# A change to a kernel

A Trainium2 kernel in raw Bass. Each change is traced through the code before it is run; then its result is given, and at the end why.

## The inputs

From the reference program:

~~~python
kernel_name = 'mk_adaln_d1_jaxref_r8_e8f9ed'
~~~

The reference program's inputs, by name, type and shape:

~~~text
L0_attn_x: float32 [8, 256, 128]
L0_attn_W_qkv: float32 [384, 128]
L0_attn_W_o: float32 [128, 128]
L0_ffn_W1: float32 [128, 512]
L0_ffn_b1: float32 [512]
L0_ffn_W2: float32 [512, 128]
L0_ffn_b2: float32 [128]
L0_ffn_ln_gamma: float32 [128]
L0_ffn_ln_beta: float32 [128]
L0_ffn_Wr: float32 [128, 8]
L0_ffn_br: float32 [8]
L0_c: float32 [8, 128]
L0_wmod: float32 [128, 768]
~~~

## The kernel

This version passes the check below. Parts that the changes do not touch are left out, as marked.

~~~python
from contextlib import ExitStack
import math
import numpy as np
import concourse.bass as bass
from concourse import mybir
F32 = mybir.dt.float32
BF16 = mybir.dt.bfloat16
F16 = mybir.dt.float16
U32 = mybir.dt.uint32
ALU = mybir.AluOpType
ACT = mybir.ActivationFunctionType
AX = mybir.AxisListType
P = 128
B, S, D = 8, 256, 128
NH, HD = 16, 8
NBLK = S // P
FF = 512
NC = FF // P
NE = 8
G = 4
HG = NH // G
# ... lines 22 to 27 left out
E_LAG = 5
AT_N1, AT_T, AT_QK, AT_SPLIT, AT_V = -10, -8, -7, -6, -5
AT_NMT = G
AT_OT, AT_Y = E_LAG + G + 1, E_LAG + G + 2
NBITS = 31
# ... lines 33 to 35 left out
K_STAT = int(P * FF * 0.1 / 2)
K_B1 = int(FF * 0.1 / 2)
K_B2 = int(D * 0.1 / 2)
SIGNS_STEP, VEC_STEP, ROWS_STEP, SIZE_STEP, BIAS_STEP, WO_STEP = 0, 0, 1, 26, 31, 7
T_END = AT_Y + G * (B - 1) + 1
LN1_AT = {1: 3, 4: 4, 8: 5, 12: 6, 16: 7}
# ... lines 42 to 48 stand in the diff
B1_COLS = P * NC - 2 * NC
MSQ_COLS = 4 * (NE + 1)
FFN_STEP = E_LAG + B * G
# ... lines 52 to 56 left out
NF = 4
assert len(SLOT) == NBITS and SLOT[-1] < W1_STEP
# ... lines 59 to 71 stand in the diff
        def sb(name, shape, dt=F32):
            return ctx.enter_context(nc.sbuf_tensor(name, shape, dt))
        def sem(name):
            return ctx.enter_context(nc.semaphore(name))
        x_all = sb("x_all", [P, B, NBLK, D])
# ... lines 77 to 83 stand in the diff
        woTg = sb("woTg", [P, B, D])
        w1_sb = sb("w1_sb", [P, FF])
# ... lines 86 to 92 stand in the diff
        br_bc = sb("br_bc", [P, NE])
        vecs = sb("vecs", [NC + 3, P])
# ... lines 95 to 100 left out
        c_in = sb("c_in", [B, D])
# ... lines 102 to 106 left out
        rows_bc = sb("rows_bc", [P, B, 2, D])
# ... lines 108 to 112 left out
        n1 = sb("n1", [P, 2, NBLK, D])
# ... lines 114 to 123 left out
        U = sb("U", [P, 2, S])
        rden = sb("rden", [P, NBLK, 2 * HG])
# ... lines 126 to 136 stand in the diff
        h2T = sb("h2T", [P, 2, 4 * P])
        sq2 = sb("sq", [P, 2, 4 * P])
        mean3 = sb("mean3", [P, 4])
        msq3 = sb("msq3", [P, 4])
        ve3 = sb("ve3", [P, 4 * NPAIR])
        rs3 = sb("rs3", [P, 4 * NPAIR])
        row_t = sb("row_t", [B, 2, D])
# ... lines 144 to 150 left out
        pr = sb("pr", [P, 2, 2, 4])
        hid = sb("hid", [P, 2, NC, 4 * P])
        yt = sb("yt", [P, 2, 4, D])
        ob = sb("ob", [P, 2, 4, D])
        b2t = sb("b2t", [P, D])
# ... lines 156 to 159 left out
        yt_flat = yt.rearrange("p a i d -> p (a i d)")
        ahead = [t[:, 0].rearrange("p h t -> p (h t)").bitcast(F32).rearrange("p (c t) -> p c t", c=NC) for t in (Qs, Ks)]
        wqkv_in = yt_flat[:, 0:3 * D].rearrange("p (j d) -> p j d", j=3)
        wo_in = yt_flat[:, 3 * D:4 * D]
        wmod_sb = ob.rearrange("p a i d -> p (a i d)")[:, 0:6 * D]
        rows = row_t
        rowt = n2[0:B, 0:2, :]
        beta_w = n2[:, 2, :]
        b1a = b1_bc
# ... lines 169 to 175 stand in the diff
                 "ln_stat", "var_done", "ln_rstd", "neg_mean", "n1_done", "t_done", "h1_done", "qk_done", "v_done", "v_out",
                 "hi_done", "res_done", "mid_done", "split_done", "s_done", "max_done", "nmT_done", "nm_split", "nmr_done", "nm_self",
                 "e_done", "exp_done", "sel_done", "pv_done", "u_done", "ut_done",
                 "rd_done", "a_done", "at_done", "at_out", "y_done", "x2_done", "rows_out",
                 "wog_done", "cand_done", "m_dve", "m_act",
                 "tot_done", "cond_done", "ln2_stat", "ln2_rstd", "n2_done", "gate_in", "gb_in", "sq_done", "sq_sum", "ln3_var", "ln3_rstd",
                 "h2T_psum", "h2T_done", "lg_psum", "lg_read", "logit_done", "ex_done", "ex_read",
                 "f1_done", "raw_act", "raw_dve", "f2_done", "gelu_done", "y_read", "ob_done", "pert_done", "b1p_done",
# ... lines 184 to 186 left out
        stack_in = [sem(f"stack_in{i}") for i in range(ROTS)]
        const_in = [sem(f"const_in{i}") for i in range(ROTS)]
# ... lines 189 to 198 stand in the diff
            k = t - offset
            return k // G if k % G == 0 and 0 <= k // G < B else None
        def lagged(t, lag):
            k = t - lag
            return (k // G, k % G, k) if 0 <= k < B * G else (None, None, None)
# ... lines 204 to 213 left out
        ACT_SETS = {name: k + 1 for k, name in enumerate(("c_e", "cols", "wrg", "beta", "cb", "cg"))}
        @block.sync
        def _(sp):
# ... lines 217 to 219 left out
            def block_in(k):
                sp.dma_start(x_all[:, k], x[k].rearrange("(i p) d -> p i d", p=P)).then_inc(x_in[k], 16)
            block_in(0)
            sp.dma_start(c_in[:, :], c).then_inc(q["c_in"], 16)
# ... lines 224 to 231 stand in the diff
            sp.dma_start(vecs[0:NC, :], b1.rearrange("(c p) -> c p", p=P)).then_inc(q["vec_in"], 16)
            for r, vec in enumerate((b2, gamma, beta)):
# ... lines 234 to 242 left out
            def gate_rows():
                sp.wait_ge(q["rows_out"], 16)
                sp.dma_start(rows_bc[:, :, 0, :], rows_dram[:, 0, :].partition_broadcast(P)).then_inc(q["gate_in"], 16)
            def last_rows():
                sp.dma_start(rows_bc[:, :, 1, :], rows_dram[:, 1, :].partition_broadcast(P)).then_inc(q["gb_in"], 16)
# ... lines 248 to 258 left out
            def stack(b):
                if b >= ROTS:
                    sp.wait_ge(q["e_done"], 3 * G * (b - ROTS + 1))
                if b == 0:
                    sp.wait_ge(q["q0_written"], 16)
                for g, hs in enumerate((slice(0, HG), slice(HG, NH)) if b == 0 else (slice(0, NH),)):
                    for stack_t, first, turn in ((Qs, 0, 0), (Ks, NPART, P * S)):
                        part = parts_dram[b, first:first + NPART].rearrange("s (d h) t -> (s d) (h t)", d=HD)
                        three = bass.AP(tensor=part.tensor, offset=part.offset + hs.start * S,
# ... lines 268 to 272 left out
            def max_rows(b):
                sp.wait_ge(q["nmr_done"], b + 1)
# ... lines 275 to 283 stand in the diff
            write_parts(1)
            fixed_rows(1)
# ... lines 286 to 302 left out
            sp.dma_start(w1_sb[:, :], w1).then_inc(q["w1_in"], 16)
            sp.dma_start(w2_sb[:, :, :], w2.rearrange("(c p) d -> p c d", p=P)).then_inc(q["w2_in"], 16)
# ... lines 305 to 310 left out
            thresholds()
            max_rows(B - 1)
# ... lines 313 to 324 stand in the diff
            gp.memset(cand[:, :].bitcast(F32), 2.0 - 2.0 ** -23).then_inc(q["cand_done"], 1)
            gp.memset(mask5[:, 0:HG, :], 0.0).then_inc(q["pool_set"], 1)
# ... lines 327 to 330 left out
            gp.memset(wrg[:, NE:NE + 1], 1.0 / D).then_inc(q["pool_set"], 1)
            own = [0]
            def rstd(n0, n1_, k):
                gp.wait_ge(q["ln_stat"], k)
                gp.tensor_scalar(ve1[:, n0:n1_], mv1[:, n0:n1_, 1], EPS, None, op0=ALU.add).then_inc(q["pool_self"], 1)
                gp.tensor_scalar(nm1[:, n0:n1_], mv1[:, n0:n1_, 0], -1.0, None, op0=ALU.mult).then_inc(q["neg_mean"], 1)
# ... lines 337 to 339 left out
            def normal(b):
# ... lines 341 to 344 left out
                for i in range(NBLK):
                    k = 2 * b + i
                    last = gp.tensor_scalar(n1[:, b % 2, i, :], x_all[:, b, i, :], nm1[:, k:k + 1], rs1[:, k:k + 1],
# ... lines 348 to 357 left out
            def gate(b):
# ... lines 359 to 361 left out
                gp.tensor_tensor(woTg[:, b, :], woT[:, :], rows_bc[:, b, 0, :], op=ALU.mult).then_inc(q["wog_done"], 1)
            def deviation(ready, batches, ve, mv, rs, done):
# ... lines 364 to 366 left out
                gp.tensor_scalar(ve[:, ks], mv[:, ks, 1], EPS, None, op0=ALU.add).then_inc(q["pool_self"], 1)
# ... lines 368 to 371 left out
            def second_normal(b):
                gp.wait_ge(q["ln2_rstd"], b + 1)
                for i in range(NBLK):
                    k = NBLK * b + i
                    last = gp.tensor_scalar(n2[:, k, :], x_all[:, b, i, :], mv1[:, k, 0:1], rs1[:, k:k + 1],
                                            op0=ALU.subtract, op1=ALU.mult)
                last.then_inc(q["n2_done"], 1)
            def router_ln(p):
                gp.wait_ge(q["ln3_var"], p + 1)
                gp.tensor_tensor(rs3[:, 4 * p:4 * p + 4], ve3[:, 4 * p:4 * p + 4], mhalf[:, 0:4], op=ALU.pow).then_inc(q["ln3_rstd"], 1)
# ... lines 382 to 402 left out
            for t in range(T_END):
# ... lines 404 to 419 left out
                b = batch_at(t, AT_SPLIT)
                if b is not None:
# ... lines 422 to 435 stand in the diff
                if p >= 2:
                    router_ln(p)
                c_exp(p)
        @block.scalar
        def _(act):
# ... lines 441 to 443 left out
            act.activation(c_e[:, :], psQ[:, 0:B], ACT.Exp, scale=-1.0).then_inc(q["act_set"], 1)
            def scaled(b):
                act.wait_ge(q["t_done"], b + 1)
                if b >= 2:
                    act.wait_ge(q["v_done"], b - 1)
                if b == 0:
                    act.wait_ge(q["dve_set"], SETS["modT"])
                act.activation(h1T[:, b % 2], psQ[:, 0:S], ACT.Identity, scale=modT[:, 1, b:b + 1],
                               bias=modT[:, 0, b:b + 1]).then_inc(q["h1_done"], 1)
# ... lines 453 to 460 left out
            def value_copy(b):
                act.wait_ge(q["v_done"], b + 1)
                if b == 0:
                    act.wait_ge(q["pool_set"], POOL_SETS)
                if b >= 4:
                    act.wait_ge(q["pv_done"], G * (b - 3))
                act.activation(Vx[:, b % 4, :, :, 0:HD],
                               psQ[:, 0:S].rearrange("p (i h d) -> p i h d", i=NBLK, h=NH),
                               ACT.Copy).then_inc(q["v_out"], 1)
            def first_parts():
                act.wait_ge(q["q0_done"], 1)
                act.activation(part8[:, 0, 0], psQ[:, 0:S], ACT.Copy).then_inc(q["q0_hi"], 1)
                act.wait_ge(q["qk_done"], 1)
                act.activation(part8[:, 0, 3], psS[1][:, 0:S], ACT.Copy).then_inc(q["hi_done"], 1)
                act.wait_ge(q["q0_res"], 1)
                act.activation(part8[:, 0, 1], resid[:, 0], ACT.Copy).then_inc(q["q0_mid"], 1)
                act.wait_ge(q["res_done"], 1)
                act.activation(part8[:, 0, 4], resid[:, 1], ACT.Copy).then_inc(q["mid_done"], 1)
# ... lines 479 to 487 left out
            def at_copy(b):
                act.wait_ge(q["at_done"], b + 1)
# ... lines 490 to 505 stand in the diff
                    act.wait_ge(q["f1_done"], 4 * (F1_ORDER.index(2 * p - 3) + 1))
                    act.wait_ge(q["lg_psum"], p - 1)
                    act.wait_ge(q["sq_done"], p - 1)
                for k in range(2):
                    b = 2 * p + k
                    act.activation(h2T[:, p % 2, S * k:S * (k + 1)], (psE[1] if p >= 2 else psQ)[:, S * k:S * (k + 1)], ACT.Identity,
                                   scale=mod2T[:, 1, b:b + 1], bias=mod2T[:, 0, b:b + 1]).then_inc(q["h2T_done"], 1)
            def gelus(n, chunks=range(NC)):
                p, w = n // 2, n % 2
                for ch in chunks:
                    if n == 0 and ch == 0:
                        act.wait_ge(q["raw_act"], NC)
                    elif n == 2 and ch == 0:
                        act.wait_ge(q["raw_dve"], NC)
                    elif n in F1_LATE:
                        act.wait_ge(q["f1_done"], 4 * F1_ORDER.index(n) + ch + 1)
                    if ch == 0 and n in F1_LATE[2:]:
                        act.wait_ge(q["f2_done"], F1_LATE[F1_LATE.index(n) - 2] + 1)
                    if n == 1 and ch == 0:
                        act.wait_ge(q["b1p_done"], 1)
                    bias = b1p[:, ch:ch + 1] if w else cols[:, ch:ch + 1]
                    source = psF[ch][:, :] if n in F1_LATE else hid_of(n)[:, ch, :]
                    act.activation(hid_of(n)[:, ch, :], source, ACT.Gelu_apprx_tanh, bias=bias).then_inc(q["gelu_done"], 1)
            def vector_columns():
                act.wait_ge(q["pe_set"], 7)
                act.activation(cols[:, :], psO[:, 0:NC + 3], ACT.Copy).then_inc(q["act_set"], 1)
                act.wait_ge(q["act_set"], ACT_SETS["cols"])
                act.activation(wrg[:, 0:NE], wr_sb[:, :], ACT.Copy, scale=cols[:, NC + 1:NC + 2]).then_inc(q["act_set"], 1)
                act.activation(woTg[:, 0, :], cols[:, NC + 2:NC + 3].broadcast_to([P, P]), ACT.Copy).then_inc(q["act_set"], 1)
            def other_modulation():
                act.wait_ge(q["pe_set"], 6)
# ... lines 537 to 561 stand in the diff
                    if b >= 2:
                        act.wait_ge(mrow_in[b % 2], 16 * (b // 2))
                    act.activation(nmT[:, b % 2, :], psO[0:2 * NH, 0:S], ACT.Copy).then_inc(q["nmr_done"], 1)
                b = batch_at(t - 1, AT_T)
                if b is not None:
                    scaled(b)
# ... lines 568 to 571 left out
                if b is not None:
                    value_copy(b)
# ... lines 574 to 589 left out
                if b is not None:
# ... lines 591 to 593 left out
                    act.activation(U[:, e % 2], psO[:, 0:S], ACT.Copy).then_inc(q["u_done"], 1)
# ... lines 595 to 605 left out
        def _(pe):
            mm = nc.tensor.matmul
            tr = nc.tensor.transpose
            ones4 = ones_b[:, :].unsqueeze(1).broadcast_to([P, HG, P])
            def spare(k):
                for _ in range(k):
                    mm(psU.rearrange("p (a k) -> p a k", a=HG), ones_b[:, :], ones4, start=True, stop=True)
# ... lines 613 to 627 left out
            def vectors():
                pe.wait_ge(q["vec_in"], 16 * 6)
                pe.wait_ge(q["dve_set"], SETS["wo"])
                tr(psO[:, 0:NC + 3], vecs[:, :], ident[0:NC + 3, 0:NC + 3]).then_inc(q["pe_set"], 1)
            def router_sums():
# ... lines 633 to 635 left out
                mm(psO[:, NE:2 * NE], woTg[:, 0, :], wr_sb[:, :], start=True, stop=True).then_inc(q["pe_set"], 1)
            def s_unit(t, j):
# ... lines 638 to 640 left out
                u, r, bank = 3 * m + j, ROT(b), psS[(3 * m + j) % 2]
# ... lines 642 to 666 left out
            def e_unit(t, j):
# ... lines 668 to 670 left out
                u, r, bank = 3 * e + j, ROT(b), psE[(3 * e + j) % 2]
# ... lines 672 to 722 left out
            def claim_x(reader):
                if free_x[0]:
                    pe.wait_ge(*free_x[0])
                free_x[0] = reader
            def c_pe_h(p):
# ... lines 728 to 732 left out
                else:
                    pe.wait_ge(q["exp_done"], 3 * G * B)
# ... lines 735 to 748 left out
            def f1_ahead(n, ch):
                bank = {(2, 1): psS[0], (2, 2): psS[1]}.get((n, ch), psQ)
# ... lines 751 to 756 left out
                elif ch < 3:
                    pe.wait_ge(q["max_done"], 3 * G * B)
                else:
                    pe.wait_ge(q["raw_dve"], 1)
                mm(bank[:, :], w1_sb[:, ch * P:(ch + 1) * P], h2T[:, n // 2], start=True, stop=True).then_inc(q["f1_done"], 1)
            def f1(n, chunks=range(NC)):
# ... lines 763 to 768 left out
                for ch in chunks:
                    if n != F1_LATE[0]:
                        pe.wait_ge(q["gelu_done"], 4 * F1_LATE[F1_LATE.index(n) - 1] + ch + 1)
                    elif ch < 3:
                        pe.wait_ge(q["raw_dve"], ch + 2)
                    else:
                        pe.wait_ge(q["exp_done"], 3 * G * B)
                    mm(psF[ch][:, :], wt[:, ch * P:(ch + 1) * P], h2T[:, p % 2], start=True, stop=True).then_inc(q["f1_done"], 1)
            def f2(n):
                p, w = n // 2, n % 2
                wt, bank = (w2p, psU) if w else (w2_sb, psO)
                if p:
                    pe.wait_ge(q["y_read"], n - 1)
                if n == 1:
                    pe.wait_ge(q["pert_done"], 2)
                    pe.wait_ge(q["x2_done"], B)
                if n == 0:
# ... lines 786 to 795 stand in the diff
                last.then_inc(q["f2_done"], 1)
# ... lines 797 to 810 stand in the diff
                    pe.wait_ge(q["dve_set"], SETS["silu"])
                else:
                    pe.wait_ge(q["v_out"], b)
                for i in range(NBLK):
                    last = tr(psQ[:, i * P:(i + 1) * P], n1[:, b % 2, i, :], ident[:, :])
                last.then_inc(q["t_done"], 1)
            def projected(b):
                pe.wait_ge(q["h1_done"], b + 1)
                if b == 0:
                    pe.wait_ge(q["dve_set"], SETS["wk"])
                for a in range(2):
                    bank = psS[1][:, 0:S] if a and b == 0 else psQ[:, a * S:(a + 1) * S]
                    last = mm(bank, wqkT[:, a, :], h1T[:, b % 2], start=True, stop=True)
                    if a == 0 and b == 0:
                        last.then_inc(q["q0_done"], 1)
                last.then_inc(q["qk_done"], 1)
            def values(b):
                pe.wait_ge(q["res_done"], b + 1)
                if b == 0:
                    pe.wait_ge(q["dve_set"], SETS["wv"])
                for i in range(NBLK):
                    last = mm(psQ[:, i * P:(i + 1) * P], h1T[:, b % 2, i * P:(i + 1) * P], wvT[:, :], start=True, stop=True)
                last.then_inc(q["v_done"], 1)
            turned(0)
            spare(1)
            projected(0)
            pe.wait_ge(q["wo_in"], 16)
# ... lines 838 to 856 stand in the diff
                e_unit(t, 0)
                e_unit(t, 1)
                b = batch_at(t, AT_NMT)
                if b is not None:
# ... lines 861 to 863 left out
                    if t > E_LAG + 1:
                        pe.wait_ge(q["u_done"], min(t - E_LAG - 1, B * G))
                    for i in range(NBLK):
                        last = mm(psO[0:2 * NH, i * P:(i + 1) * P], nmHL[:, b % 2, i, :], mask5[:, HG, :], start=True, stop=True)
                    last.then_inc(q["nmT_done"], 1)
                if t == 0:
                    s_unit(t, 1)
                    spare(2)
                if n is not None and t < E_LAG:
                    total(n)
                    spare(2)
# ... lines 875 to 894 left out
                if b is not None:
                    claim_x((q["at_out"], b + 1))
                    pe.wait_ge(q["a_done"], G // 2 * (b + 1))
# ... lines 898 to 930 left out
                if t == BIAS_STEP:
                    pe.wait_ge(q["b2m_done"], 1)
                    claim_x((q["rank_read"], 1))
                    mm(psX[:, 0:2 * P], ones_b[:, :], b2m.rearrange("p a d -> p (a d)"), start=True, stop=True).then_inc(q["b2rank"], 1)
# ... lines 935 to 954 left out
        def _(v):
            ve = nc.vector
            own = [0]
            def then_self(inst):
                own[0] += 1
                inst.then_inc(q["dve_self"], 1)
                v.wait_ge(q["dve_self"], own[0])
            def absolute(dst, src):
                return ve.tensor_scalar(dst.bitcast(U32), src.bitcast(U32), 0x7FFFFFFF, None, op0=ALU.bitwise_and)
            def ln1(b):
                v.wait_ge(x_in[b], 16)
                for i in range(NBLK):
                    last = ve.bn_stats(st1[:, 2 * b + i, :], x_all[:, b, i, :])
                then_self(last)
# ... lines 969 to 989 stand in the diff
            ve.tensor_scalar(ve1[:, 0:NBLK], mv1[:, 0:NBLK, 1], EPS, None, op0=ALU.add).then_inc(q["var_done"], 1)
            ve.tensor_scalar(nm1[:, 0:NBLK], mv1[:, 0:NBLK, 0], -1.0, None, op0=ALU.mult).then_inc(q["neg_mean"], 1)
            v.wait_ge(q["act_set"], 1)
            ds(ve.tensor_scalar(c_e[:, :], c_e[:, :], 1.0, None, op0=ALU.add))
# ... lines 994 to 996 left out
            ds(ve.tensor_tensor(c_s[:, :], psQ[:, 0:B], c_e[:, :], op=ALU.mult))
            v.wait_ge(q["neg_mean"], 1)
            v.wait_ge(q["ln_rstd"], 1)
            for i in range(NBLK):
                last = ve.tensor_scalar(n1[:, 0, i, :], x_all[:, 0, i, :], nm1[:, i:i + 1], rs1[:, i:i + 1],
                                        op0=ALU.add, op1=ALU.mult)
# ... lines 1003 to 1005 left out
            ds(ve.tensor_scalar(modT[:, 1, :], psE[0][:, B:2 * B], 1.0, None, op0=ALU.add))
            ds(ve.tensor_scalar(wqkT[:, 0, :].rearrange("p (d h) -> p h d", d=HD),
                                psS[0][:, 0:P].rearrange("p (h d) -> p h d", h=NH), float(HD) ** -0.5, None, op0=ALU.mult))
            ds(ve.tensor_copy(wqkT[:, 1, :].rearrange("p (d h) -> p h d", d=HD),
                              psS[0][:, P:2 * P].rearrange("p (h d) -> p h d", h=NH)))
            ds(ve.tensor_copy(wvT[:, :], psS[0][:, 2 * P:3 * P]))
            ln1(1)
            def first_split():
                v.wait_ge(q["q0_hi"], 1)
                ve.tensor_tensor(resid[:, 0], psQ[:, 0:S], part8[:, 0, 0], op=ALU.subtract).then_inc(q["q0_res"], 1)
                v.wait_ge(q["hi_done"], 1)
                ve.tensor_tensor(resid[:, 1], psS[1][:, 0:S], part8[:, 0, 3], op=ALU.subtract).then_inc(q["res_done"], 1)
                v.wait_ge(q["q0_mid"], 1)
                ve.tensor_tensor(part8[:, 0, 2], resid[:, 0], part8[:, 0, 1], op=ALU.subtract).then_inc(q["q0_split"], 1)
                v.wait_ge(q["mid_done"], 1)
                ve.tensor_tensor(part8[:, 0, 5], resid[:, 1], part8[:, 0, 4], op=ALU.subtract).then_inc(q["split_done"], 1)
            pg = psE[1][0:B, :].rearrange("b (r d) -> b r d", r=4)
            def gate_sizes():
                v.wait_ge(q["pe_set"], 5)
                ds(absolute(rows[:, :, :], pg[:, 0:4:3, :]))
                v.wait_ge(q["dve_set"], SETS["absg"])
                ds(ve.tensor_scalar(rows[:, :, :], rows[:, :, :], 0.25, None, op0=ALU.max))
            def gate_signs():
                ds(ve.tensor_scalar(rowt[:, :, :], pg[:, 0:4:3, :], 0.0, -2.0, op0=ALU.is_lt, op1=ALU.mult))
                v.wait_ge(q["dve_set"], SETS["sgn"])
                ds(ve.scalar_tensor_tensor(rows[:, :, :], rowt[:, :, :], 1.0, rows[:, :, :], op0=ALU.add, op1=ALU.mult))
            def router_constants():
                v.wait_ge(q["pe_set"], 8)
                ds(ve.tensor_copy(gsum[:, 0:NE], psO[:, 0:NE]))
                ds(ve.tensor_tensor(gsum[:, NE:2 * NE], psO[:, NE:2 * NE], br_bc[:, :], op=ALU.add))
                v.wait_ge(q["pool_set"], POOL_SETS)
            def dve_counts(n):
# ... lines 1038 to 1049 stand in the diff
                v.wait_ge(q["cond_done"], n + 1)
                ve.scalar_tensor_tensor((cand if flip else cur)[:, :], cand[:, :], flip, bits_x, op0=ALU.bitwise_xor,
                                        op1=ALU.bitwise_or).then_inc(q["cand_done"], 1)
            def maxima(t, j):
# ... lines 1054 to 1057 left out
                bank = psS[(3 * m + j) % 2]
                if j == 0:
                    ve.tensor_reduce(nmax[:, b % 2, 0, HG * g:HG * (g + 1)], bank.rearrange("p (h k) -> p h k", h=HG),
                                     axis=AX.X, op=ALU.max, negate=True).then_inc(q["max_done"], 1)
                else:
                    h = HG * g + 2 * (j - 1)
                    ve.tensor_reduce(nmax[:, b % 2, 1, h:h + 2], bank.rearrange("p (h k) -> p h k", h=2),
                                     axis=AX.X, op=ALU.max, negate=True).then_inc(q["max_done"], 1)
            def split_maxima(b):
# ... lines 1067 to 1071 left out
                v.wait_ge(q["max_done"], 3 * G * (b + 1))
# ... lines 1073 to 1083 left out
            def squares(p):
# ... lines 1085 to 1087 left out
                ve.tensor_tensor(sq2[:, p % 2], h2T[:, p % 2], h2T[:, p % 2], op=ALU.mult).then_inc(q["sq_done"], 1)
# ... lines 1089 to 1100 left out
            def router_logits(p):
# ... lines 1102 to 1104 left out
                then_self(ve.tensor_tensor(lg[:, :, :], lg[:, :, :], e8(rs3[:, 4 * p:4 * p + 4]), op=ALU.mult))
                then_self(ve.tensor_tensor(lg[:, :, :], lg[:, :, :], g8(gsum[:, NE:2 * NE]), op=ALU.add))
                then_self(ve.tensor_reduce(lmax[:, :], lg[:, :, :], axis=AX.X, op=ALU.max))
                ve.tensor_tensor(lg[:, :, :], lg[:, :, :], e8(lmax[:, :]), op=ALU.subtract).then_inc(q["logit_done"], 1)
            def router_weights(p):
                v.wait_ge(q["ex_done"], p + 1)
                ve.tensor_reduce(esum[:, :], ex[:, :, :], axis=AX.X, op=ALU.add)
                then_self(ve.tensor_reduce(esum1[:, :], ex[:, :, 1:NE], axis=AX.X, op=ALU.add))
                then_self(ve.reciprocal(esum[:, :], esum[:, :]))
                ve.tensor_tensor(pr[:, p % 2, 0, :], ex[:, :, 0], esum[:, :], op=ALU.mult)
                ve.tensor_tensor(pr[:, p % 2, 1, :], esum1[:, :], esum[:, :], op=ALU.mult).then_inc(q["ex_read"], 1)
                v.wait_ge(q["ex_read"], p + 1)
                if p:
                    v.wait_ge(q["ob_done"], p)
                for w in range(2):
                    last = ve.tensor_tensor(yt[:, w], (b2p_bc if w else b2_bc)[:, :].unsqueeze(1).broadcast_to([P, 4, D]),
                                            pr[:, p % 2, w, :].unsqueeze(2).broadcast_to([P, 4, D]), op=ALU.mult)
                then_self(last)
# ... lines 1123 to 1154 stand in the diff
                then_self(absolute(a, w))
                v.wait_ge(q["cand_done"], NBITS + 1)
                v.wait_ge(q["thr_in"], 16)
                then_self(ve.tensor_scalar(t0, a, top.bitcast(F32), None, op0=ALU.is_ge))
                then_self(ve.scalar_tensor_tensor(t1, a, bot.bitcast(F32), t0, op0=ALU.is_le, op1=ALU.is_gt))
                then_self(ve.tensor_tensor(t1, t1, t0, op=ALU.subtract))
            def perturb(w, dst):
                then_self(ve.scalar_tensor_tensor(dst, w, 0.8, msk[:, 1], op0=ALU.mult, op1=ALU.mult))
                ve.tensor_tensor(dst, dst, w, op=ALU.add).then_inc(q["pert_done"], 1)
            def tiers(low, high, w, dst, tmp, k, done, turn):
                then_self(ve.tensor_scalar(tmp, high, float(k - 1), None, op0=ALU.is_le))
                ve.scalar_tensor_tensor(dst, low, float(k - 1), tmp, op0=ALU.is_le, op1=ALU.is_gt).then_inc(q["rank_read"], 1)
                v.wait_ge(q["rank_read"], turn)
                then_self(ve.tensor_tensor(dst, dst, tmp, op=ALU.subtract))
                then_self(ve.scalar_tensor_tensor(dst, w, 0.8, dst, op0=ALU.mult, op1=ALU.mult))
                ve.tensor_tensor(dst, dst, w, op=ALU.add).then_inc(q[done], 1)
            def bias_sizes():
                v.wait_ge(q["bc_in"], 32)
                v.wait_ge(q["act_set"], ACT_SETS["cols"])
                absolute(colsa[:, :], cols[:, :])
                absolute(b1a[:, :], b1_bc[:, :]).then_inc(q["b1abs_done"], 1)
            def bias_mask(i):
                v.wait_ge(q["b1abs_done"], 1)
                ve.tensor_scalar(rmask[:, i], b1a[:, :], colsa[:, i:i + 1], 0.0, op0=ALU.is_gt, op1=ALU.add,
                                 accum_out=b1_over[:, i:i + 1]).then_inc(q["b1m_done"], 1)
            def perturb_b1():
                v.wait_ge(q["b1rank"], 1)
                tiers(psX[:, B1_COLS:B1_COLS + NC], b1_over[:, :], cols[:, 0:NC], b1p[:, :], rtmp[:, :], K_B1, "b1p_done", 2)
            def b2_masks():
                then_self(absolute(b2a[:, :], b2_bc[:, :]))
                for k, op in enumerate((ALU.is_gt, ALU.is_lt)):
                    last = ve.tensor_scalar(b2m[:, k], b2a[:, :], colsa[:, NC:NC + 1], None, op0=op)
                last.then_inc(q["b2m_done"], 1)
            def perturb_b2():
                v.wait_ge(q["b2rank"], 1)
                tiers(psX[:, 0:P], psX[:, P:2 * P], b2_bc[:, :], b2p_bc[:, :], b2t[:, :], K_B2, "b2p_done", 1)
            def remainder(b):
                v.wait_ge(q["hi_done"], b + 1)
# ... lines 1193 to 1201 stand in the diff
            ds(ve.tensor_copy(woT[:, :], psO[:, 0:P]))
            ln1(2)
# ... lines 1204 to 1211 left out
            for t in range(T_END):
                n = sel_bit(t)
                k, ch = AHEAD.get(t - 1, (None, None))
                if k == 2:
                    v.wait_ge(q["f1_done"], NC + ch + 1)
                    bank = {1: psS[0], 2: psS[1]}.get(ch, psQ)
                    ve.tensor_copy(hid_of(2)[:, ch, :], bank[:, :]).then_inc(q["raw_dve"], 1)
                if MOMENT_STEP <= t <= MOMENT_STEP + 1:
                    router_moments(t - MOMENT_STEP)
# ... lines 1221 to 1242 left out
                if b is not None:
                    v.wait_ge(q["y_done"], b + 1)
                    ve.tensor_tensor(x_all[:, b], x_all[:, b], psX[:, 0:S].rearrange("p (i d) -> p i d", i=NBLK),
                                     op=ALU.add).then_inc(q["x2_done"], 1)
                b, g, e = lagged(t, E_LAG + 1)
                if b is not None and g % 2:
# ... lines 1249 to 1254 left out
                    ve.tensor_tensor(A[:, b % 2, :, HG * HD * (g - 1):HG * HD * (g + 1)].rearrange("p i (h d) -> p i h d", h=2 * HG),
                                     pu[:, :, :, 0:HD], rden[:, :, :].unsqueeze(3).broadcast_to([P, NBLK, 2 * HG, HD]),
                                     op=ALU.mult).then_inc(q["a_done"], 1)
# ... lines 1258 to 1284 left out
            router_weights(0)
            for n in range(2 * NPAIR):
                combine(n)
                p = n // 2 + 1
                if p < NPAIR and n % 2 == 0:
                    if p >= 2:
# ... lines 1291 to 1299 stand in the diff
def bf16_bits(a):
    return (np.ascontiguousarray(a, np.float32).view(np.uint32) >> 16).astype(np.uint16)
def constants():
    rest = slopes()
    sp = []
    for _ in range(3):
# ... lines 1306 to 1318 left out
_INS = [("L0_attn_x", "x"), ("L0_attn_W_qkv", "w_qkv"), ("L0_attn_W_o", "w_o"), ("L0_ffn_W1", "w1"), ("L0_ffn_b1", "b1"),
        ("L0_ffn_W2", "w2"), ("L0_ffn_b2", "b2"), ("L0_ffn_ln_gamma", "gamma"), ("L0_ffn_ln_beta", "beta"),
# ... lines 1321 to 1330 left out
    thr = nc.dram_tensor("thr_out", [2, 2], mybir.dt.uint32, kind="Internal").ap()
# ... lines 1332 to 1336 left out
~~~

## The check

Each version is built for the chip and then run in the instruction-level simulator with its race detector on. The run must end, and the outputs must be finite and agree with the reference within bounds. A version can fail by a data race, a semaphore race, a deadlock, NaN or inf, wrong values, a read of memory that it has not written, or a refusal by the build. The simulator fills memory that was never written with NaN and refuses most reads of bytes that still belong to an earlier tile. The race detector takes semaphore waits and drains, with what follows from them, as order. Queue order serves between TensorE's matmuls and transposes, except in the row-tile case below; on another engine it does not order a compute instruction's write after an earlier compute instruction's read, whatever the distance. It also counts as data races, when nothing orders them, two engines on one PSUM bank and 32-partition quadrant, reads included; two matmuls from different row tiles of one tiling mode into one bank and quadrant; and two Pool instructions in which different Q7 cores both read or both write the same 16 partitions, the cores being counted from each operand's start partition. A wait on an engine's compute instruction covers its earlier compute instructions. Most reads of SBUF or PSUM bytes last written under another tensor's name are refused, padding included.

## Change 1, to the kernel above

~~~diff
--- before.py
+++ after.py
@@ -42,7 +42,7 @@
 AT_STAT2 = AT_Y
 LATE = 5
 RSTD2_AT = {AT_Y + G * b + (b >= LATE): b for b in range(B - 1)}
-NORM2_AT = {AT_Y + G * b + 1 + (b >= LATE): b for b in range(B - 1)}
+NORM2_AT = {AT_Y + G * b + 1 + (b >= LATE): b for b in range(B - 3)}
 MOMENT_STEP, SQUARE_STEP = 37, 34
 W1_STEP, W2_STEP = 33, 38
 SLOT = [t for t in range(-2, B * G) if t not in (23, 27, 31)]
@@ -59,13 +59,10 @@
 NPAIR = B // 2
 BY_ACT = [n for n, t in enumerate(SLOT) if 0 <= t < E_LAG]
 POOL_SETS = 10
-HALF_SETS = 17
-HALF = P // 2
-ON_ACT = FF
-TOP, BOT = 0, 1
-SIGNED_ALL = 2 * (K_STAT - 1) - P * FF
-SIGNED_TOP = 2 * (P * FF - K_STAT) - P * FF
-SIGNED_BOT = 2 * (K_STAT - 1) - HALF * ON_ACT
+HALF_SETS = 1 + 8 + 8
+QUART = P // 4
+ON_ACT = 3 * FF
+TOP_LIMIT, BOT_LIMIT = 2 * (P * FF - K_STAT), 2 * (K_STAT - 1)
 def adaln_block(nc, x, w_qkv, w_o, w1, b1, w2, b2, gamma, beta, wr, br, c, wmod,
                 k_const, q_const, ident_c, parts_dram, rows_dram, thr_dram, out):
     with ExitStack() as ctx:
@@ -77,7 +74,8 @@
         ident = sb("ident", [P, P])
         mask5 = sb("mask5", [P, HG + 1, P], BF16)
         ones_b = sb("ones_b", [P, P], BF16)
-        halves = sb("halves", [P, 2, P], F16)
+        quarters = sb("quarters", [P, 2, P], F16)
+        limit = sb("limit", [P, 2])
         wqkT = sb("wqkT", [P, 2, D])
         wvT = sb("wvT", [P, D])
         woT = sb("woT", [P, D])
@@ -86,7 +84,7 @@
         w2_sb = sb("w2_sb", [P, NC, D])
         w1p = sb("w1p", [P, FF])
         w2p = sb("w2p", [P, NC, D])
-        wa = sb("wa", [P, 2 * FF])
+        wa = sb("wa", [P, 4 * FF])
         b1_bc = sb("b1_bc", [P, FF])
         b2_bc = sb("b2_bc", [P, D])
         b2p_bc = sb("b2p_bc", [P, D])
@@ -126,11 +124,10 @@
         A = sb("A", [P, 2, NBLK, D])
         AT = sb("AT", [P, S])
         msk = sb("msk", [P, 4, FF], BF16)
-        acc = sb("acc", [P, 2], F16)
-        acc_d = sb("acc_d", [P, 2], F16)
-        acc_z = sb("acc_z", [P, 2], F16)
-        cand = sb("cand", [P, 2], U32)
-        cur = sb("cur", [P, 2], U32)
+        acc = sb("acc", [P, 1], F16)
+        acc_d = sb("acc_d", [P, 1], F16)
+        cand = sb("cand", [P, 1], U32)
+        cur = sb("cur", [P, 1], U32)
         thr = sb("thr", [P, 4], U32)
         nm1 = sb("nm1", [P, B * NBLK])
         n2 = sb("n2", [P, B * NBLK, D])
@@ -169,7 +166,7 @@
         b2a = yt_flat[:, 0:D]
         banks = [ctx.enter_context(nc.psum_tensor(f"bank{i}", [P, 512], F32)) for i in range(8)]
         psS, psE, psO, psU, psQ, psX = banks[0:2], banks[2:4], banks[4], banks[5], banks[6], banks[7]
-        bits_x = psX[:, B1_COLS - 8:B1_COLS - 6].bitcast(U32)
+        bits_x = psX[:, B1_COLS - 8:B1_COLS - 7].bitcast(U32)
         x_in = [sem(f"x_in{b}") for b in range(B)]
         names = ["qkvw_in", "wo_in", "q0_done", "q0_hi", "q0_res", "q0_mid", "q0_split", "q0_written", "c_in", "ident_in", "wmod_in", "modrow_in", "wa_act", "wa_dve", "vec_in", "wa_in", "w1_in", "w2_in", "bc_in", "thr_out", "thr_in", "mask_set",
                  "pool_set", "half_set", "dve_set", "act_set", "pe_set",
@@ -189,10 +186,10 @@
         group_in = [sem(f"group_in{i}") for i in range(2)]
         stored = [sem(f"stored{i}") for i in range(2)]
         mrow_in = [sem(f"mrow_in{i}") for i in range(2)]
-        b_scratch = msk[:, 2:4].rearrange("p a f -> p (a f)")
-        d_scratch = b_scratch[:, ON_ACT:2 * FF]
+        scratch = msk.rearrange("p a f -> p (a f)")
         psF = (psS[0], psS[1], psQ, psE[0])
         assert len(psF) == NF
+        LAST_PIECES = ((psU, range(2)), (psX, range(2, 3)), (psS[0], range(3, 4)))
         block = ctx.enter_context(nc.Block())
         ROT = lambda b: b % ROTS
         def batch_at(t, offset):
@@ -224,8 +221,9 @@
             sp.dma_start(wmod_sb[:, 0:2 * D], wmod[:, 0:2 * D]).then_inc(q["wmod_in"], 16)
             block_in(1)
             sp.dma_start(wo_in[:, :], w_o).then_inc(q["wo_in"], 16)
-            sp.dma_start(wa[0:HALF, :], w1.rearrange("(p r) f -> p (r f)", r=2)).then_inc(q["wa_in"], 16)
-            sp.dma_start(wa[HALF:P, :], w2.rearrange("(p r) d -> p (r d)", r=8)).then_inc(q["wa_in"], 16)
+            for w, weights in enumerate((w1, w2)):
+                twice = bass.AP(tensor=weights.tensor, offset=weights.offset, ap=[[0, 2], [4 * FF, QUART], [1, 4 * FF]])
+                sp.dma_start(wa[2 * QUART * w:2 * QUART * (w + 1), :], twice).then_inc(q["wa_in"], 16)
             sp.dma_start(wmod_sb[:, 2 * D:6 * D], wmod[:, 2 * D:6 * D]).then_inc(q["modrow_in"], 16)
             fixed_rows(0)
             block_in(2)
@@ -275,9 +273,8 @@
                 sp.dma_start(Qs[R_S:R_E, ROT(b)], nmT[:, b % 2, :]).then_inc(mrow_in[b % 2], 16)
             def thresholds():
                 sp.wait_ge(q["cand_done"], NBITS + 1)
-                sp.dma_start(thr_dram[0:1, :], cur[0:1, :]).then_inc(q["thr_out"], 16)
-                sp.dma_start(thr_dram[1:2, :], cur[HALF:HALF + 1, :]).then_inc(q["thr_out"], 16)
-                sp.wait_ge(q["thr_out"], 32)
+                sp.dma_start(thr_dram.rearrange("a b -> (a b)").unsqueeze(1), cur[0:P:QUART, :]).then_inc(q["thr_out"], 16)
+                sp.wait_ge(q["thr_out"], 16)
                 sp.dma_start(thr[:, :], thr_dram.rearrange("a b -> (a b)").partition_broadcast(P)).then_inc(q["thr_in"], 16)
             write_first()
             stack(0)
@@ -313,12 +310,13 @@
             for p in range(NPAIR - 1):
                 sp.wait_ge(q["ob_done"], p + 1)
                 sp.dma_start(out[2 * p:2 * p + 2].rearrange("b (i t) d -> t (b i) d", t=P), ob[:, p % 2]).then_inc(stored[p % 2], 16)
-            for k in range(2):
+            for k, (_, blocks) in enumerate(LAST_PIECES):
+                b, i = B - 2 + blocks[0] // NBLK, blocks[0] % NBLK
                 sp.wait_ge(q["ob_done"], NPAIR + k)
-                sp.dma_start(out[B - 2 + k].rearrange("(i t) d -> t i d", t=P),
-                             ob[:, (NPAIR - 1) % 2, NBLK * k:NBLK * (k + 1)]).then_inc(stored[(NPAIR - 1) % 2], 16)
+                sp.dma_start(out[b, i * P:(i + len(blocks)) * P].rearrange("(i t) d -> t i d", t=P),
+                             ob[:, (NPAIR - 1) % 2, blocks[0]:blocks[-1] + 1]).then_inc(stored[(NPAIR - 1) % 2], 16)
             sp.wait_ge(stored[0], 16 * 2)
-            sp.wait_ge(stored[1], 16 * 3)
+            sp.wait_ge(stored[1], 16 * (1 + len(LAST_PIECES)))
         @block.gpsimd
         def _(gp):
             gp.memset(ones_b[:, :], 1.0).then_inc(q["pool_set"], 1)
@@ -422,14 +420,16 @@
                     lower_parts(b)
                 if 0 <= t - WO_STEP < B:
                     gate(t - WO_STEP)
+                if MOMENT_STEP <= t <= MOMENT_STEP + 1:
+                    router_ln(t - MOMENT_STEP)
                 if t in NORM2_AT:
                     second_normal(NORM2_AT[t])
                 if t in RSTD2_AT:
                     second_rstd(RSTD2_AT[t])
-                if MOMENT_STEP <= t <= MOMENT_STEP + 1:
-                    router_ln(t - MOMENT_STEP)
                 if t == FFN_STEP:
                     c_exp(0)
+            second_normal(B - 3)
+            second_normal(B - 2)
             second_rstd(B - 1)
             second_normal(B - 1)
             for p in range(1, NPAIR):
@@ -490,16 +490,16 @@
                 if b:
                     act.wait_ge(q["y_done"], b)
                 act.activation(AT[:, :], psX[:, 0:S], ACT.Copy).then_inc(q["at_out"], 1)
-            def sign_count(n, col, width):
+            def sign_count(n):
                 if n == 0:
                     act.wait_ge(q["wa_dve"], 1)
                 act.wait_ge(q["cand_done"], n + 1)
                 if n:
                     act.wait_ge(q["tot_done"], n)
-                scratch = msk[:, 0:2].rearrange("p a f -> p (a f)") if col == TOP else b_scratch[:, 0:width]
-                with nc.allow_low_precision(reason="sums of up to 1024 signs are integers that float16 holds"):
-                    act.activation(scratch, wa[:, 0:width], ACT.Sign, bias=cand[:, col:col + 1].bitcast(F32),
-                                   scale=-(1.0 - 2.0 ** -24), accum_out=acc[:, col:col + 1]).then_inc(q["m_act"], 1)
+                width = 4 * FF if n in BY_ACT else ON_ACT
+                with nc.allow_low_precision(reason="sums of up to 2048 signs are integers that float16 holds"):
+                    act.activation(scratch[:, 0:width], wa[:, 0:width], ACT.Sign, bias=cand[:, 0:1].bitcast(F32),
+                                   scale=-(1.0 - 2.0 ** -24), accum_out=acc[:, :]).then_inc(q["m_act"], 1)
             def c_act_h(p):
                 act.wait_ge(q["h2T_psum"], p + 1)
                 if p >= 2:
@@ -537,25 +537,22 @@
                 act.activation(mod2T[:, 0, :], psE[0][:, 0:B], ACT.Copy).then_inc(q["act_set"], 1)
                 act.activation(mod2T[:, 1, :], psE[0][:, B:2 * B], ACT.Identity, bias=1.0).then_inc(q["act_set"], 1)
             scaled(0)
+            first_parts()
+            value_copy(0)
             act.wait_ge(q["wa_in"], 32)
             act.activation(wa[:, 0:FF], wa[:, 0:FF], ACT.Abs).then_inc(q["wa_act"], 1)
-            first_parts()
+            scaled(1)
             act.wait_ge(q["wa_act"], 1)
-            sign_count(0, TOP, 2 * FF)
-            value_copy(0)
-            sign_count(0, BOT, ON_ACT)
-            scaled(1)
-            sign_count(1, TOP, 2 * FF)
+            sign_count(0)
             high_parts(1)
-            sign_count(1, BOT, ON_ACT)
+            sign_count(1)
             for t in range(T_END):
                 n = sel_bit(t)
                 b = batch_at(t - 1, AT_OT)
                 if b is not None and b < B - 1:
                     at_copy(b)
                 if n is not None:
-                    sign_count(n, TOP, 2 * FF)
-                    sign_count(n, BOT, 2 * FF if n in BY_ACT else ON_ACT)
+                    sign_count(n)
                 b = batch_at(t, AT_NMT)
                 if b is not None:
                     act.wait_ge(q["nmT_done"], b + 1)
@@ -786,10 +783,11 @@
                     pe.wait_ge(q["w2_in"], 16)
                 pe.wait_ge(q["gelu_done"], 4 * (n + 1))
                 for i in range(4):
-                    if n == 2 * NPAIR - 1 and i == 2:
+                    if n == 2 * NPAIR - 1 and i >= 2:
                         last.then_inc(q["f2_done"], 1)
-                        claim_x(None)
-                        bank = psX
+                        if i == 2:
+                            claim_x(None)
+                        bank = LAST_PIECES[i - 1][0]
                     for ch in range(NC):
                         last = mm(bank[:, i * P:(i + 1) * P], hid_of(n)[:, ch, i * P:(i + 1) * P], wt[:, ch, :],
                                   start=(ch == 0), stop=(ch == NC - 1), skip_group_check=True)
@@ -797,14 +795,14 @@
             def total(n):
                 if n is None:
                     return
-                if n not in BY_ACT:
-                    pe.wait_ge(q["m_dve"], sum(k not in BY_ACT for k in range(n + 1)))
                 if n == 0:
                     pe.wait_ge(q["half_set"], HALF_SETS)
                 claim_x((q["cand_done"], n + 2))
-                mm(psX[:, 0:2], halves[:, 1, :], (acc_z if n in BY_ACT else acc_d)[:, :], start=True, stop=False)
-                pe.wait_ge(q["m_act"], 2 * (n + 1))
-                mm(psX[:, 0:2], halves[:, 0, :], acc[:, :], start=False, stop=True).then_inc(q["tot_done"], 1)
+                if n not in BY_ACT:
+                    pe.wait_ge(q["m_dve"], sum(k not in BY_ACT for k in range(n + 1)))
+                    mm(psX[:, 0:1], quarters[:, 1, :], acc_d[:, :], start=True, stop=False)
+                pe.wait_ge(q["m_act"], n + 1)
+                mm(psX[:, 0:1], quarters[:, 0, :], acc[:, :], start=n in BY_ACT, stop=True).then_inc(q["tot_done"], 1)
             def turned(b):
                 pe.wait_ge(q["n1_done"], b + 1)
                 if b == 0:
@@ -838,19 +836,20 @@
             tr(psO[:, 0:P], wo_in[:, :], ident[:, :]).then_inc(q["pe_set"], 1)
             spare(4)
             values(0)
+            turned(1)
+            projected(1)
+            spare(2)
             pe.wait_ge(q["modrow_in"], 16)
             mm(psE[1][0:B, 0:512], c_s[:, :], wmod_sb[:, 2 * D:6 * D], start=True, stop=True).then_inc(q["pe_set"], 1)
             pe.wait_ge(q["dve_set"], SETS["modT"])
             for j in range(2):
                 last = mm(psE[0][:, j * B:(j + 1) * B], wmod_sb[:, (3 + j) * D:(4 + j) * D], c_s[:, :], start=True, stop=True)
             last.then_inc(q["pe_set"], 1)
-            turned(1)
             total(0)
-            projected(1)
-            spare(4)
             vectors()
+            spare(2)
+            values(1)
             total(1)
-            values(1)
             for t in range(T_END):
                 n = sel_bit(t)
                 s_unit(t, 0)
@@ -969,21 +968,18 @@
                 for i in range(NBLK):
                     last = ve.bn_aggr(mv1[:, 2 * b + i, :], st1[:, 2 * b + i, :])
                 last.then_inc(q["ln_stat"], 1)
-            OFFSETS = ((acc_d, (SIGNED_BOT - SIGNED_TOP) // 2), (acc_z, (SIGNED_ALL - SIGNED_TOP) // 2))
-            def half_sums():
-                for i in range(2):
-                    for lo, hi in ((0, HALF), (HALF, P)):
-                        for left, right in ((0, HALF), (HALF, P)):
-                            ve.memset(halves[lo:hi, i, left:right], float(i + 1) if lo == left else 0.0).then_inc(q["half_set"], 1)
-                for tile, offset in OFFSETS:
-                    for lo in (0, HALF):
-                        ve.memset(tile[lo:lo + HALF, TOP:TOP + 1], float(offset // 63)).then_inc(q["half_set"], 1)
-                for tile, offset in OFFSETS:
-                    for lo in (0, HALF):
-                        v.wait_ge(q["half_set"], 8 + 2 * len(OFFSETS))
-                        ve.memset(tile[lo:lo + 1, TOP:TOP + 1], float(offset - 63 * (offset // 63))).then_inc(q["half_set"], 1)
-                ve.memset(acc_z[:, BOT:BOT + 1], 0.0).then_inc(q["half_set"], 1)
-            half_sums()
+            def quarter_sums():
+                ve.memset(quarters[:, :, :], 0.0).then_inc(q["half_set"], 1)
+                for lo in range(0, P, QUART):
+                    top = lo // QUART % 2 == 0
+                    for v_, width in enumerate((ON_ACT, 4 * FF)):
+                        ve.memset(limit[lo:lo + QUART, v_:v_ + 1],
+                                  float((TOP_LIMIT if top else BOT_LIMIT) - QUART * width)).then_inc(q["half_set"], 1)
+                v.wait_ge(q["half_set"], 1)
+                for lo in range(0, P, QUART):
+                    for i in range(2):
+                        ve.memset(quarters[lo:lo + QUART, i, lo:lo + QUART], float(i + 1)).then_inc(q["half_set"], 1)
+            quarter_sums()
             ds = lambda inst: inst.then_inc(q["dve_set"], 1)
             ln1(0)
             v.wait_ge(q["ln_stat"], 1)
@@ -1038,12 +1034,15 @@
                 if n in BY_ACT:
                     return
                 v.wait_ge(q["cand_done"], n + 1)
-                with nc.allow_low_precision(reason="counts of up to 1024 are integers that float16 holds"):
-                    ve.tensor_scalar(d_scratch, wa[:, ON_ACT:2 * FF], cand[:, BOT:BOT + 1].bitcast(F32), 0.0, op0=ALU.is_le,
-                                     op1=ALU.add, accum_out=acc_d[:, BOT:BOT + 1]).then_inc(q["m_dve"], 1)
+                with nc.allow_low_precision(reason="counts of up to 512 are integers that float16 holds"):
+                    ve.tensor_scalar(scratch[:, ON_ACT:4 * FF], wa[:, ON_ACT:4 * FF], cand[:, 0:1].bitcast(F32), 0.0, op0=ALU.is_le,
+                                     op1=ALU.add, accum_out=acc_d[:, :]).then_inc(q["m_dve"], 1)
             def decide(n):
                 v.wait_ge(q["tot_done"], n + 1)
-                ve.tensor_scalar(bits_x, psX[:, 0:2], float(SIGNED_ALL if n in BY_ACT else SIGNED_BOT), float(1 << (NBITS - 1 - n)), op0=ALU.is_le,
+                if n == 0:
+                    v.wait_ge(q["half_set"], HALF_SETS)
+                way = 1 if n in BY_ACT else 0
+                ve.tensor_scalar(bits_x, psX[:, 0:1], limit[:, way:way + 1], float(1 << (NBITS - 1 - n)), op0=ALU.is_le,
                                  op1=ALU.mult).then_inc(q["cond_done"], 1)
             def next_cand(n):
                 flip = (1 << (NBITS - 1 - n)) >> 1
@@ -1123,32 +1122,33 @@
                 then_self(ve.tensor_tensor(yt[:, 1], yt[:, 1], yt[:, 0], op=ALU.add))
             def combine(n):
                 p, w = n // 2, n % 2
+                xp = x_all[:, 2 * p:2 * p + 2].rearrange("p b i d -> p (b i) d")
                 if w == 0:
-                    pieces = ((psO, range(4)),)
-                elif p < NPAIR - 1:
-                    pieces = ((psU, range(4)),)
-                else:
-                    pieces = ((psU, range(2)), (psX, range(2, 4)))
-                for k, (bank, blocks) in enumerate(pieces):
-                    bs = slice(blocks[0], blocks[-1] + 1)
+                    v.wait_ge(q["f2_done"], n + 1)
+                    for i in range(4):
+                        last = ve.scalar_tensor_tensor(yt[:, 0, i], psO[:, i * P:(i + 1) * P], pr[:, p % 2, 0, i:i + 1],
+                                                       yt[:, 1, i], op0=ALU.mult, op1=ALU.add)
+                    last.then_inc(q["y_read"], 1)
+                    v.wait_ge(q["y_read"], n + 1)
+                    if p == 0:
+                        v.wait_ge(q["gb_in"], 16)
+                    for k in range(2):
+                        last = ve.tensor_tensor(yt[:, 0, NBLK * k:NBLK * (k + 1)], yt[:, 0, NBLK * k:NBLK * (k + 1)],
+                                                rows_bc[:, 2 * p + k, 1, :].unsqueeze(1).broadcast_to([P, NBLK, D]), op=ALU.mult)
+                    then_self(last)
+                    then_self(ve.tensor_tensor(yt[:, 0], yt[:, 0], xp, op=ALU.add))
+                    return
+                for k, (bank, blocks) in enumerate(LAST_PIECES if p == NPAIR - 1 else ((psU, range(4)),)):
                     v.wait_ge(q["f2_done"], n + 1 + k)
                     for i in blocks:
-                        last = ve.scalar_tensor_tensor(yt[:, w, i], bank[:, i * P:(i + 1) * P], pr[:, p % 2, w, i:i + 1],
-                                                       yt[:, 1 - w, i], op0=ALU.mult, op1=ALU.add)
+                        last = ve.scalar_tensor_tensor(yt[:, 1, i], bank[:, i * P:(i + 1) * P], pr[:, p % 2, 1, i:i + 1],
+                                                       rows_bc[:, 2 * p + i // NBLK, 1, :], op0=ALU.mult, op1=ALU.mult)
                     last.then_inc(q["y_read"], 1)
+                    if p >= 2 and k == 0:
+                        v.wait_ge(stored[p % 2], 16 * (p // 2))
                     v.wait_ge(q["y_read"], n + 1 + k)
-                    if w:
-                        for i in blocks[::NBLK]:
-                            b = 2 * p + i // NBLK
-                            last = ve.tensor_tensor(yt[:, 1, i:i + NBLK], yt[:, 1, i:i + NBLK],
-                                                    rows_bc[:, b, 1, :].unsqueeze(1).broadcast_to([P, NBLK, D]), op=ALU.mult)
-                        if p == 0 and k == 0:
-                            v.wait_ge(q["gb_in"], 16)
-                        if p >= 2 and k == 0:
-                            v.wait_ge(stored[p % 2], 16 * (p // 2))
-                        then_self(last)
-                        xp = x_all[:, 2 * p:2 * p + 2].rearrange("p b i d -> p (b i) d")
-                        ve.tensor_tensor(ob[:, p % 2, bs], yt[:, 1, bs], xp[:, bs], op=ALU.add).then_inc(q["ob_done"], 1)
+                    bs = slice(blocks[0], blocks[-1] + 1)
+                    ve.tensor_tensor(ob[:, p % 2, bs], yt[:, 1, bs], yt[:, 0, bs], op=ALU.add).then_inc(q["ob_done"], 1)
             def find_tiers(ready, w, a, top, bot):
                 t0, t1 = msk[:, 0], msk[:, 1]
                 v.wait_ge(q[ready], 16)
@@ -1193,9 +1193,9 @@
                 v.wait_ge(q["split_done"], b)
                 pq = psQ.rearrange("p (a t) -> p a t", a=2)
                 ve.tensor_tensor(resid[:, :, :], pq, part8[:, b % 2, 0:4:3, :], op=ALU.subtract).then_inc(q["res_done"], 1)
+            first_split()
             v.wait_ge(q["wa_in"], 32)
-            absolute(wa[:, FF:2 * FF], wa[:, FF:2 * FF]).then_inc(q["wa_dve"], 1)
-            first_split()
+            absolute(wa[:, FF:4 * FF], wa[:, FF:4 * FF]).then_inc(q["wa_dve"], 1)
             v.wait_ge(q["wa_dve"], 1)
             dve_counts(0)
             v.wait_ge(q["pe_set"], 4)
@@ -1291,9 +1291,9 @@
                         router_moments(p)
                     router_logits(p)
                 elif p < NPAIR:
-                    router_weights(p)
                     if p + 1 < NPAIR:
                         squares(p + 1)
+                    router_weights(p)
 def slopes():
     start = 2 ** (-2 ** (-(math.log2(NH) - 3)))
     return np.asarray([start * start ** i for i in range(NH)], np.float32)
~~~

### Trace

1. Hunks in order.
- NORM2_AT covers batches 0..4 only.
- New QUART=32, ON_ACT=1536, TOP_LIMIT and BOT_LIMIT. `halves` becomes `quarters`, `limit` is new, and `wa` grows to [P, 2048] fp32.
- `acc`, `acc_d`, `cand`, `cur` and `bits_x` become one column. `acc_z` goes.
- `scratch` is all of `msk`. LAST_PIECES uses psU, psX, psS[0].
- SP: each weight is loaded twice into `wa`, one DMA writes the thresholds, and three DMAs store the last pair.
- Pool: router_ln moves before the normals, and second_normal(5) and (6) run after the loop.
- ACT: one sign_count per bit, with a reordered prologue.
- PE: f2 gets a third piece, total is new, and the prologue is reordered.
- DVE: quarter_sums, dve_counts, decide, combine, first_split before the abs, squares before router_weights.

2. Does `wa` hold what the search assumes? `[[0, 2], [4 * FF, QUART], [1, 4 * FF]]` gives 2 × 32 × 2048 elements, and each weight has 65536 = 32·2048. w1 fills partitions 0-31 and again 32-63; w2 fills 64-95 and 96-127. The destination has 64 × 2048, so the counts agree. A source may repeat. Two DMAs give wa_in 32, which ACT and DVE both await. Source rank 3 against destination rank 2 is builder behaviour that the Trainium skill does not say.

3. Counting arithmetic. Sign gives +1 for w ≤ cand, so a quarter sums to 2·count − 32·width. With all 2048 columns on ACT the test is sum ≤ LIMIT − 32·2048, which is `limit[:,1]`. With 1536 on ACT, DVE adds its 512-column counts through `quarters[:,1]` of value 2, giving 2·count − 32·1536, which is `limit[:,0]`. TOP_LIMIT 2(N−K) and BOT_LIMIT 2(K−1) equal the old conditions with N=65536. float16 holds integers up to 2048, and ACT's largest sum is 2048. The arithmetic is exact.

4. half_set: 1 (zeroing) + 4·2 limits + 4·2 blocks = 17, equal to `1 + 8 + 8`. The blocks overwrite the zeroed tile after `v.wait_ge(q["half_set"], 1)`. All increments come from DVE in order, so value 1 means the zeroing finished. PE waits 17 at n=0. decide(0) waits 17 before reading `limit`.

5. Is `scratch` shared unsafely? BY_ACT is n=2..6. At n=2 ACT writes columns 0:2048, over DVE's 1536:2048 of n=1. ACT waits tot_done 2. total(1) had waited m_dve 2 and m_act 2, so DVE's write is ordered. At n=7 DVE writes again after cand_done 8, which follows tot_done 7, which follows m_act 7. `acc` and `acc_d` are reused along the same chain. For BY_ACT there is one matmul, `start=n in BY_ACT` True. For the others start is on `quarters[:,1]` and the second accumulates. find_tiers takes msk after cand_done NBITS+1, by which time all counts are over.

6. bits_x is psX column 496, written by decide from psX column 0. next_cand waits cond_done. The next total is held by `claim_x((q["cand_done"], n + 2))`, so PE does not meet DVE in the bank. cand is rewritten only after tot_done, that is after both its readers.

7. Thresholds: `cur[0:P:QUART, :]` reads partitions 0, 32, 64, 96: w1 top, w1 bottom, w2 top, w2 bottom, the old flat order. The partition step is on dim 0 of a DMA. One DMA gives 16, and the wait is 16.

8. Prologue cycle? ACT: scaled(0), first_parts, value_copy(0), abs, scaled(1), sign_count(0), high_parts(1), sign_count(1). DVE: first_split, abs, dve_counts(0). PE: values(0), turned(1), projected(1), modulation, total(0), vectors, values(1), total(1). first_parts and first_split exchange q0_hi, q0_res, hi_done, res_done, and neither waits on later code. values(0) needs res_done 1. value_copy(0) needs v_done 1. turned(1) needs v_out 1. scaled(1) needs t_done 2. projected(1) needs h1_done 2. sign_count(0) needs wa_dve, which comes after first_split. total(0) then has its counts. vectors() needs dve_set "wo", and DVE reaches it after pe_set 4, already issued. None of these closes a loop.

9. Does values(1) before total(1) block? It needs res_done 2 from remainder(1), which needs hi_done 2 from high_parts(1); that needs qk_done 2, already given. If DVE ran decide(1) before remainder(1) this would be a cycle. The prologue calls after `ln1(2)` are left out, so the question stays open, and nothing printed shows that order.

10. psQ in the new order: turned(1) writes after v_out 1. projected(1) writes all 512 columns after h1_done 2, hence after ACT's read. values(1) follows res_done 2. The pe_set numbering keeps its order: 4 wo, 5 gate rows, 6 mod2T, 7 vectors.

11. Pool: RSTD2_AT puts b=6 at t=11+24+1=36, so second_normal(5) and (6) find ln2_rstd at 7. They now follow c_exp(0) of t=37, which presumably waits for DVE's logits of pair 0. Could PE want n2 of pair 2 before giving those logits? Pair 2 goes through psE[1] after all exps (`pe.wait_ge(q["exp_done"], 3 * G * B)`), and ACT's copy for it waits `lg_psum` 1, which suggests that pair 0's logits are issued earlier. PE's tail order is left out. Pairs 0 and 1 need batches 0..3 only, whose steps are unchanged.

12. combine, even n: yt[:,0] = psO·pr0 + yt[:,1], then y_read is awaited. It is multiplied by the gate (gb_in waited at p=0) and closed by then_self, then x is added and closed by then_self. Odd n: yt[:,1] = psU·pr1·gate. Its earlier reader was covered by y_read n. ob = yt1 + yt0 equals (bias + both experts)·gate + x. Only one tensor input is in PSUM. The next router_weights rewrites yt after `v.wait_ge(q["ob_done"], p)`.

13. Last pair, n=7: f2_done reaches 8 after blocks 0-1, 9 after block 2, 10 after block 3. DVE waits 8, 9, 10. At i=3 the bank is psS[0], whose last reader was a gelu, and `gelu_done` 32 was awaited first. Its columns are 384:512 on both sides. DVE reads psU while PE writes psX, then psX while PE writes psS[0], so the banks are distinct. y_read runs 8, 9, 10 with matching waits.

14. Stores: ob_done 4, 5, 6 map to out[6, 0:256], out[7, 0:128], out[7, 128:256] with ob blocks 0:2, 2:3, 3:4. stored[1] ends at 16·4 = 64, the awaited value. DVE's wait stored[1] ≥ 16 at p=3 precedes any of the last three, since those follow ob_done 4.

15. squares(p+1) before router_weights(p): both stood before combine(2p) already. y_read comes only from combine, so PE loses nothing. c_exp(p+1) is behind h2T work, not ahead of it. The wait guarding sq2 is left out and unchanged.

16. Space: `wa` adds 4 KiB and `limit` a few bytes. The total cannot be formed.

17. Weighing: no fault follows from the printed lines. The riskiest new access is block 3 into psS[0], closed by `pe.wait_ge(q["gelu_done"], 4 * (n + 1))`. The remaining doubt is a cycle through unseen DVE prologue or PE tail order, or a refusal of the doubled DMA source. The forecast is a pass.

Verdict before the run: it passes the check (chance of passing: 77 in 100).

### Result

The version passed the check. It also gave the right result on a Trainium2 chip.

## Why change 1 passed

A near version failed with a data race:

~~~text
RaceCondition: Single-core race (core 0)
READ(n2) without proper synchronization with prior op WRITE(n2) which is Pool instruction #202, but this READ is only synchronized with Pool instructions through #199.
Prior Instruction I-574 :  PL TensorScalarPtr wait:S[ln2_rstd]>=6 out=[dt.float32@n2_set+1280:[[2048, 128], [1, 128]]] in=[dt.float32@x_all_set+1280:[[2048, 128], [1, 128]], dt.float32@mv1_set+20:[[32, 128], [1, 1]], dt.float32@rs1_set+10:[[16, 128], [1, 1]]] op0=AluOpType.subtract reverse0=False op1=AluOpType.mult reverse1=False apply_transpose=False is_tensor_scalar_addr=False is_scalar_tensor_tensor=False is_tensor_tensor_scan=False negate_second_output=False 
[cut]
~~~

From that version to this one:

~~~diff
--- before.py
+++ after.py
@@ -43,5 +43,5 @@
 LATE = 5
 RSTD2_AT = {AT_Y + G * b + (b >= LATE): b for b in range(B - 1)}
-NORM2_AT = {AT_Y + G * b + 1 + (b >= LATE): b for b in range(B - 1) if b != LATE}
+NORM2_AT = {AT_Y + G * b + 1 + (b >= LATE): b for b in range(B - 3)}
 MOMENT_STEP, SQUARE_STEP = 37, 34
 W1_STEP, W2_STEP = 33, 38
@@ -429,5 +429,6 @@
                 if t == FFN_STEP:
                     c_exp(0)
-            second_normal(LATE)
+            second_normal(B - 3)
+            second_normal(B - 2)
             second_rstd(B - 1)
             second_normal(B - 1)
~~~

The easiest place to break is the order in which Pool fills `n2`. `second_normal(b)` ends with `last.then_inc(q["n2_done"], 1)`. This is one shared counter, so a value of 6 says that six batches are done but not which ones. It means batches 0 to 5 only if the first six calls are those of batches 0 to 5, as they are in ascending order. Here `NORM2_AT` stops at batch 4 through `for b in range(B - 3)`. After the loop come `second_normal(B - 3)`, `second_normal(B - 2)` and `second_normal(B - 1)`, that is 5, 6 and 7, so the order is 0 to 7 as before.

The near version kept batch 6 in the loop (`if b != LATE`) and ran `second_normal(LATE)` afterwards, giving 0 to 4, 6, 5, 7. Its sixth increment came from batch 6. The message names a Pool write at `n2_set+1280`, which is k = 10, the first block of batch 5. It has `wait:S[ln2_rstd]>=6` and is Pool instruction #202. The read was ordered only through #199, likely the last write of batch 6, reached by a wait for count 6. The reader's wait is not printed.

The rule comes from the code and the message: a wait on a count that one engine's compute instructions raise covers that engine's compute instructions up to the increment that reaches it, whatever batch the reader means.

The trace in hindsight. The forecast was right, but it rests on finding no fault; the deciding order was never tested. Step 11 asked whether moving batches 5 and 6 could deadlock, and did not ask whether `n2_done` still counts batches in ascending order. Step 17 put the riskiest access at block 3 into psS[0] instead. Steps 9 and 11 rested on left-out DVE prologue and PE tail code, step 2 on unknown builder behaviour, step 15 on an unseen wait, and step 16 formed no space total. The pass settles the doubts about a cycle, the doubled source and space for this build; the chip run also gave the right result.

To carry over. When calls that increment one shared counter are moved or deferred, list their new issue order and check that each count still stands for the item its waiter reads.
